# A change to a kernel

A Trainium2 kernel in raw Bass. Each change is traced through the code before it is run; then its result is given, and at the end why.

## The inputs

From the reference program:

~~~python
kernel_name = 'mk_pixart_seq_d1_seqx_r4_340e06'
~~~

The reference program's inputs, by name, type and shape:

~~~text
x: float32 [4, 1024, 256]
cond_1024: float32 [4, 256]
ctx_1024: float32 [4, 77, 256]
mask_BxS2_ik0: int32 [4, 77]
L0_xcond_ln1_g: float32 [256]
L0_xcond_ln1_b: float32 [256]
L0_xcond_ln3_g: float32 [256]
L0_xcond_ln3_b: float32 [256]
L0_xcond_ln2_g: float32 [256]
L0_xcond_ln2_b: float32 [256]
L0_xcond_sa_wq: float32 [256, 256]
L0_xcond_sa_bq: float32 [256]
L0_xcond_sa_wk: float32 [256, 256]
L0_xcond_sa_bk: float32 [256]
L0_xcond_sa_wv: float32 [256, 256]
L0_xcond_sa_bv: float32 [256]
L0_xcond_sa_wo: float32 [256, 256]
L0_xcond_sa_bo: float32 [256]
L0_xcond_ca_wq: float32 [256, 256]
L0_xcond_ca_bq: float32 [256]
L0_xcond_ca_wk: float32 [256, 256]
L0_xcond_ca_bk: float32 [256]
L0_xcond_ca_wv: float32 [256, 256]
L0_xcond_ca_bv: float32 [256]
L0_xcond_ca_wo: float32 [256, 256]
L0_xcond_ca_bo: float32 [256]
L0_xcond_tp_w: float32 [256, 768]
L0_xcond_tp_b: float32 [768]
L0_xcond_w1: float32 [256, 1024]
L0_xcond_b1: float32 [1024]
L0_xcond_w2: float32 [1024, 256]
L0_xcond_b2: float32 [256]
~~~

## The kernel

This version passes the check below. Parts that the changes do not touch are left out, as marked.

~~~python
from contextlib import ExitStack
import concourse.bass as bass
from concourse import mybir
ALU = mybir.AluOpType
ACT = mybir.ActivationFunctionType
AX_X = mybir.AxisListType.X
F32 = mybir.dt.float32
F32R = mybir.dt.float32r
I32 = mybir.dt.int32
P = 128
B, T, D = 4, 1024, 256
NK = 77
NKE = NK + NK % 2
H, HD = 16, 16
# ... lines 15 to 17 left out
HG = 4
NG = H // HG
GW = HG * HD
BG = B * NG
CH = 512
TPC = CH // P
CPB = T // CH
NCH = B * CPB
# ... lines 26 to 31 left out
SCALE = HD ** -0.5
MASKED = -1e30
VW = 2 * HD
ROWS_SPLIT = 4 * HD
ROW_MASK = ROWS_SPLIT
ROWS_SCORE = 96
ROW_MAX = 96
ROWS = 98
# ... lines 40 to 45 left out
def need(eng, sem, value):
    if not isinstance(value, int) or value > 0:
        eng.wait_ge(sem, value)
# ... lines 49 to 56 left out
class Arena:
    def __init__(self, nc, stack, tag):
        self.nc, self.stack, self.tag = nc, stack, tag
    def sb(self, name, shape, dt=F32):
        return self.stack.enter_context(self.nc.sbuf_tensor(f"{self.tag}_{name}", shape, dt))
    def ps(self, name, shape):
        return self.stack.enter_context(self.nc.psum_tensor(f"{self.tag}_{name}", shape, F32))
    def sem(self, name):
        return self.stack.enter_context(self.nc.semaphore(f"{self.tag}_{name}"))
    def sems(self, name, n):
        return [self.sem(f"{name}{i}") for i in range(n)]
def words(ap):
    return ap.bitcast(F32)
def chunked(w):
    return w.rearrange("(c p) n -> p c n", p=P)
def column(v):
# ... lines 73 to 86 stand in the diff
        self.residual_in = [m.sems(f"residual_in{i}_", 2) for i in range(2)]
# ... lines 88 to 95 stand in the diff
        eng.wait_ge(zero, base + 1)
        eng.memset(words(self.rows[i][ROW_MAX:ROWS, :, :, :]), 1.0).then_inc(zero, 1)
    def load_self(self, sp, s, n, par):
        for which in range(2):
# ... lines 100 to 118 stand in the diff
            src = s["attn"].rearrange("(b g) c t p e -> b g c p t e", b=B)[k, g, par]
            sp.dma_start(self.att[par][:, :, g * GW:(g + 1) * GW], src).then_inc(sem, 16)
        sp.dma_start(self.x[par][:, :, :], x_dram[2 * k + par]).then_inc(sem, 16)
        sp.dma_start(self.badd[par][:, :], s["badd"][k][:, row * D:(row + 1) * D].to_broadcast([P, D]))\
            .then_inc(sem, 16)
# ... lines 124 to 131 stand in the diff
    with ExitStack() as stack:
        m = Arena(nc, stack, "setup")
        ctx = m.sb("ctx", [NK, B, D])
        ctxT = m.sb("ctxT", [P, DC, B * NK])
        wk, wv = m.sb("ca_wk", [P, DC, D]), m.sb("ca_wv", [P, DC, D])
        kfull = m.sb("kfull", [P, DC, B * NK])
        khi, klo = (m.sb(n, [P, DC, B * NK], F32R) for n in ("khi", "klo"))
        vaug = m.sb("vaug", [NK, B, H, VW])
        mask_i, mask_f = m.sb("mask_i", [NK, B], I32), m.sb("mask_f", [NK, B])
        maskrow_i = m.sb("maskrow_i", [BG, HG * NK], I32)
# ... lines 142 to 156 left out
        const, zero, own, ctxT_ps, ctxT_sb, k_ps, khi_sb, k_sb, klo_sb, v_ps, ones_sb, v_sb = (
# ... lines 158 to 162 left out
        dve_rows, pool_rows = m.sem("dve_rows"), m.sem("pool_rows")
        block = stack.enter_context(nc.Block())
        @block.sync
        def _(sp):
# ... lines 167 to 186 left out
            for part, src in enumerate((khi, klo)):
                for c in range(DC):
                    dst = s["ck"][part].rearrange("(b c r) k -> c r b k", b=B, c=DC)[c]
                    sp.dma_start(dst, words(src[:, c, :]).rearrange("r (b k) -> r b k", b=B)).then_inc(stored, 16)
            sp.wait_ge(v_sb, B)
            sp.dma_start(s["cv"].rearrange("n k e -> k n e"),
                         vaug.rearrange("k b (g h) e -> k (b g) (h e)", g=NG)).then_inc(stored, 16)
            sp.wait_ge(maskrow_sb, 1)
            sp.dma_start(s["cmask"].rearrange("n u k -> (n u) k"), words(maskrow[:, :])).then_inc(stored, 16)
# ... lines 196 to 200 left out
        def _(pool):
            pool.memset(ident[:, :], 0.0).then_inc(zero, 1)
            pool.memset(half[:, 0, :], EPS).then_inc(const, 1)
            pool.memset(half[:, 1, :], -0.5).then_inc(const, 1)
            pool.wait_ge(zero, 1)
            pool.affine_select(out=ident[:, :], in_=ident[:, :], compare_op=ALU.not_equal, fill=1.0,
                               base=0, pattern=[[-1, P]], channel_multiplier=1).then_inc(const, 1)
            pool.memset(vaug[:, :, :, HD:VW], 1.0).then_inc(ones_sb, 1)
            pool.wait_ge(ones_sb, 1)
# ... lines 210 to 216 stand in the diff
                                   ALU.subtract).then_inc(klo_sb, 1)
        @block.scalar
        def _(act):
            act.dma_start(cond[:, :], a["cond"]).then_inc(cond_in, 16)
            act.dma_start(tpw[:, :, :], chunked(a["tp_w"])).then_inc(tp_in, 16)
            act.dma_start(tprow[:, :], a["tp_b"].rearrange("(u n) -> u n", u=1).to_broadcast([B, 3 * D])).then_inc(tp_in, 16)
            for n, name in enumerate(("sa_bo", "ca_bo", "b2")):
                act.dma_start(brow[:, n * D:(n + 1) * D],
                              a[name].rearrange("(u n) -> u n", u=1).to_broadcast([B, D])).then_inc(tp_in, 16)
# ... lines 226 to 228 left out
            act.activation(sig[:, :], cond[:, :], ACT.Exp, scale=-1.0).then_inc(e_sb, 1)
            for c in range(DC):
                act.wait_ge(k_sb, c + 1)
                act.activation(khi[:, c, :], kfull[:, c, :], ACT.Copy).then_inc(khi_sb, 1)
        @block.tensor
        def _(pe):
# ... lines 235 to 262 left out
            for n in range(3):
                dst = prow[n // 2][0:B, (n % 2) * D:(n % 2 + 1) * D]
# ... lines 265 to 318 left out
        last = dve.bn_stats(stats[:, t, :], x[:, t, :])
# ... lines 320 to 323 left out
        last = dve.bn_aggr(moments[:, t, :], stats[:, t, :])
# ... lines 325 to 331 left out
        last = dve.tensor_scalar(xhat[:, t, :], x[:, t, :], moments[:, t, 0:1], rstd[:, t:t + 1],
                                 ALU.subtract, ALU.mult)
    return last
def turn(pe, banks, tokens, ident, sem):
    for c in range(DC):
        for t in range(TPC):
            last = pe.transpose(banks[c][:, t * P:(t + 1) * P], tokens[:, t, c * P:(c + 1) * P], ident[:, :])
        last.then_inc(sem, 1)
def self_qkv(nc, a, W, s, shared):
    ident, half, col = W["ident"], W["half"], W["col"]
    x_dram = chunk_view(a["x"])
    NQK = 2 * DC
    with ExitStack() as stack:
# ... lines 345 to 348 left out
        full = [m.sb(f"full{i}", [P, NQK, CH]) for i in range(2)]
        hi = [m.sb(f"hi{i}", [P, NQK, CH], F32R) for i in range(2)]
        lo = [m.sb(f"lo{i}", [P, NQK, CH], F32R) for i in range(2)]
        vaug = [m.sb(f"vaug{i}", [P, TPC, H, VW]) for i in range(2)]
        turned = [m.ps(f"turned{c}", [P, CH]) for c in range(DC)]
        qk_ps = [m.ps(f"qk{i}", [P, CH]) for i in range(NQK)]
        v_ps = [m.ps(f"v{i}", [P, 2 * D]) for i in range(TPC // 2)]
        x_in, stored = shared.x_in, shared.qkv_stored
        own, pool_own, ones, stats_done, rstd_done, xhat_done, turned_done, hT_done = (
            m.sem(n) for n in ("own", "pool_own", "ones", "stats_done", "rstd_done", "xhat_done", "turned_done",
# ... lines 359 to 365 stand in the diff
            def step(k, par):
                n = 2 * k + par
                if live(k, par, NCH) and not (isinstance(k, int) and k == 0):
                    sp.wait_ge(xhat_done, n - 1)
                    sp.dma_start(x[par][:, :, :], x_dram[n]).then_inc(x_in[par], 16)
                if isinstance(k, int) and n == NCH + 1:
# ... lines 372 to 375 left out
                if live(k2, p2, NCH):
# ... lines 377 to 379 left out
                    for i in range(NQK):
                        which, c = i // DC, i % DC
                        for part, src in enumerate((hi, lo)):
                            dst = s["qk"][which, part].rearrange("(b c g) q r t -> b c q g r t", b=B, c=DC)
                            sp.dma_start(dst[k2, c, p2], words(src[p2][:, i, :]))\
                                .then_inc(stored[p2], 16)
                    sp.wait_ge(vaug_done, 2 * (n2 + 1))
                    for g in range(NG):
                        dst = s["v"].rearrange("(b g) p t e -> b g p t e", b=B)[k2, g, :, p2 * TPC:(p2 + 1) * TPC, :]
                        sp.dma_start(dst, vaug[p2][:, :, g * HG:(g + 1) * HG, :].rearrange("p t h e -> p t (h e)"))\
                            .then_inc(stored[p2], 16)
            steps(sp, step, NCH + 3, 4, NCH)
        @block.gpsimd
# ... lines 393 to 407 stand in the diff
                    pool.wait_ge(stats_done, n + 1)
                    need(pool, xhat_done, n)
                    rstd_of(pool, moments, rstd, half, pool_own, n + 1).then_inc(rstd_done, 1)
                k2, p2 = back(k, par, 2)
                if live(k2, p2, NCH):
                    n2 = 2 * k2 + p2
                    need(pool, stored[p2], 16 * QKV_STORES * k2)
                    for i in range(NQK):
                        pool.wait_ge(hi_done, NQK * n2 + i + 1)
                        pool.tensor_tensor(lo[p2][:, i, :], full[p2][:, i, :], hi[p2][:, i, :].bitcast(F32),
                                           ALU.subtract).then_inc(lo_done, 1)
            steps(pool, step, NCH + 2, 4, NCH)
        @block.vector
        def _(dve):
            dve.wait_ge(ones, 2)
            def step(k, par):
                n = 2 * k + par
                if live(k, par, NCH):
                    dve.wait_ge(x_in[par], 16 * (k + 1))
                    norm_stats(dve, x[par], stats, moments, own, n + 1).then_inc(stats_done, 1)
# ... lines 428 to 445 left out
        def _(act):
            def step(k, par):
                n = 2 * k + par
                if live(k, par, NCH):
                    for c in range(DC):
# ... lines 451 to 453 left out
                        act.activation(hT[par][:, c, :], turned[c][:, :], ACT.Identity, scale=col[:, 0, c:c + 1],
                                       bias=col[:, 1, c:c + 1]).then_inc(hT_done, 1)
# ... lines 456 to 464 left out
        def _(pe):
            def step(k, par):
# ... lines 467 to 472 left out
                if live(k1, p1, NCH):
# ... lines 474 to 482 left out
                    for t in range(TPC):
# ... lines 484 to 486 left out
                            last = pe.matmul(v_ps[t // 2][:, (t % 2) * D:(t % 2 + 1) * D],
                                             hT[p1][:, c, t * P:(t + 1) * P], W["sa_wv"][:, c, :],
                                             start=(c == 0), stop=(c == DC - 1))
# ... lines 490 to 506 stand in the diff
        self.order = [("max", 0, j) for j in range(tiles)] + [("maxT", 0, 0)] + [("max", 1, j) for j in range(2 * LEAD)]
        for u in range(NU):
            for st in range(KT):
                self.order += [("max", *self.tile(u, st, 0))]
                if st == OUT_STEP:
                    self.order += [("out", u - 1, 0)]
                if st == MAXT_STEP:
                    self.order += [("maxT", u + 1, 0)]
                self.order += [("max", *self.tile(u, st, 1))]
# ... lines 516 to 522 left out
    def at(self, kind, u, j):
        if isinstance(u, int):
            return self.number[kind, u, j], self.number[kind, u, j] % 2
        base = self.number[kind, 4, j] - 4 * self.per_unit
        return base + self.per_unit * u, base % 2
def self_attention(nc, a, W, s, shared):
    ident = W["ident"]
    NMAX = HG * TPC
    NEXP = HG * KT
    NB, EXP_SHIFT = 3, HG * (KT // 2) + 2
    exp_bank = [(i + (i >= EXP_SHIFT)) % NB for i in range(NEXP)]
    with ExitStack() as stack:
        m = Arena(nc, stack, "sa")
        q, kk, v = shared.rows[0:2], shared.rows[2:4], shared.v
        maxima = [m.sb(f"maxima{i}", [P, NMAX]) for i in range(2)]
        maxrows, maxT = m.sb("maxrows", [P, 2, NMAX], F32R), m.sb("maxT", [2 * NMAX, P], F32R)
        zeros, minus = m.sb("zeros", [P, NMAX]), m.sb("minus", [P, NMAX])
        o_sb = m.sb("o_sb", [P, CH])
        inv = m.sb("inv", [P, TPC, HG])
        o_out = [m.sb(f"o_out{i}", [P, TPC, HG, HD]) for i in range(2)]
        NP_ = 4
        probs = [m.sb(f"probs{i}", [P, HG, CH]) for i in range(NP_)]
        slot = [m.ps(f"slot{i}", [P, T]) for i in range(2)]
        s_exp = [m.ps(f"s_exp{i}", [P, CH]) for i in range(NB)]
        o_ps = m.ps("o", [P, CH])
        slots = Slots()
        rows_in, out_done = shared.self_in, m.sems("out_done", 2)
        zero, max_in, filled, emptied, negated, own, s_done, exp_done, pv_done, o_done, inv_done, w_in = (
            m.sem(n) for n in ("zero", "max_in", "filled", "emptied", "negated", "own", "s_done", "exp_done",
                               "pv_done", "o_done", "inv_done", "w_in"))
        block = stack.enter_context(nc.Block())
        @block.sync
        def _(sp):
            def max_rows(u, par, qc):
                sp.wait_ge(emptied, slots.at("maxT", u, 0)[0] + 1)
                rows = words(q[par][ROW_MAX:ROWS, qc, :, :]).rearrange("r h (t p) -> r (h t) p", t=TPC)
                sp.dma_start(rows, words(maxT[:, :])).then_inc(max_in, 16)
# ... lines 560 to 583 left out
            for qc in range(CPB):
                sp.wait_ge(out_done[qc], 16 * BG)
            sp.wait_ge(w_in, 32)
        @block.gpsimd
        def _(pool):
            pool.memset(zeros[:, :], 0.0).then_inc(zero, 1)
            pool.wait_ge(zero, 1)
            def negate(u, qc):
                pool.wait_ge(emptied, slots.at("max", u, NMAX - 1)[0] + 1)
                if not isinstance(u, int) or u > 0:
                    pool.wait_ge(filled, slots.at("maxT", u - 1, 0)[0] + 1)
                pool.tensor_tensor(minus[:, :], zeros[:, :], maxima[qc][:, :], ALU.subtract).then_inc(own, 1)
                pool.wait_ge(own, 2 * u + 1)
                pool.tensor_tensor(maxrows[:, 0, :], minus[:, :], zeros[:, :], ALU.subtract).then_inc(own, 1)
                pool.wait_ge(own, 2 * u + 2)
                pool.tensor_tensor(maxrows[:, 1, :], minus[:, :], maxrows[:, 0, :].bitcast(F32), ALU.subtract)\
                    .then_inc(negated, 1)
            negate(0, 0)
            for name in ("w1", "w2"):
# ... lines 603 to 610 stand in the diff
        @block.tensor
        def _(pe):
            def take(kind, u, j):
                number, which = slots.at(kind, u, j)
                need(pe, emptied, number - 1)
                return slot[which]
            def score_max(u, par, qc, j):
                h, t = j // TPC, j % TPC
                dst = take("max", u, j)
                tile = q[par][0:ROWS_SCORE, qc, h, t * P:(t + 1) * P]
                for c in range(CPB):
                    last = pe.matmul(dst[:, c * CH:(c + 1) * CH], tile, kk[par][0:ROWS_SCORE, c, h, :],
                                     start=True, stop=True)
                last.then_inc(filled, 1)
            def turn_max(u):
                pe.wait_ge(negated, u + 1)
                pe.transpose(take("maxT", u, 0)[0:2 * NMAX, 0:P],
                             maxrows[:, :, :].bitcast(F32).rearrange("p r j -> p (r j)"), ident[:, :])\
                    .then_inc(filled, 1)
            def turn_out(u):
                pe.wait_ge(o_done, u + 1)
                dst = take("out", u, 0)
# ... lines 633 to 635 left out
            def values(u, par, st):
# ... lines 637 to 642 left out
                last.then_inc(pv_done, 1)
            def prologue():
                pe.wait_ge(rows_in[0], SELF_LOADS)
# ... lines 646 to 651 left out
            def step(k, par):
                n = 2 * k + par
                more = live(k, par, BG - 1)
                k1, p1 = back(k, par, -1)
                for qc in range(CPB):
                    u = CPB * n + qc
                    next_par, next_qc = (par, 1) if qc == 0 else (1 - par, 0)
                    pe.wait_ge(max_in, 16 * (u + 1))
                    for st in range(KT):
# ... lines 661 to 668 stand in the diff
                                    if more or qc == 0:
                                        score_max(u + 1, next_par, next_qc, j)
                                elif more:
                                    if qc == 0 and j == NMAX:
                                        pe.wait_ge(rows_in[1 - par], SELF_LOADS * (k1 + 1))
                                    score_max(u + 2, 1 - par, qc, j - NMAX)
                            if h == 1:
                                if st > 0:
                                    values(u, par, st - 1)
# ... lines 678 to 687 left out
        def _(act):
# ... lines 689 to 702 left out
        def _(dve):
            def item(kind, u, j):
                number, which = slots.at(kind, u, j)
                dve.wait_ge(filled, number + 1)
                return slot[which]
            def reduce(u, qc, j):
                dve.tensor_reduce(maxima[qc][:, j:j + 1], item("max", u, j)[:, :], AX_X, ALU.max).then_inc(emptied, 1)
            def take_max(u):
                need(dve, max_in, 16 * u)
                dve.tensor_copy(maxT[:, :], item("maxT", u, 0)[0:2 * NMAX, 0:P]).then_inc(emptied, 1)
# ... lines 713 to 717 left out
            def scale_out(u, qc, k_):
                if not isinstance(u, int) or u > 0:
                    dve.wait_ge(emptied, slots.at("out", u - 1, 0)[0] + 1)
                sums = item("out", u, 0)[:, 0:CH].rearrange("p (t h e) -> p t h e", t=TPC, h=HG)
                dve.reciprocal(inv[:, :, :], sums[:, :, :, HD]).then_inc(inv_done, 1)
                dve.wait_ge(inv_done, u + 1)
                need(dve, out_done[qc], 16 * k_)
                dve.tensor_tensor(o_out[qc][:, :, :, :], sums[:, :, :, 0:HD],
                                  inv.rearrange("p t (h e) -> p t h e", e=1).to_broadcast([P, TPC, HG, HD]),
                                  ALU.mult).then_inc(emptied, 1)
# ... lines 728 to 754 left out
class Residual:
    def __init__(self, m, W, s, shared, x_dram, wo, row, gain):
        self.W, self.s, self.shared, self.x_dram, self.wo, self.row, self.gain = W, s, shared, x_dram, wo, row, gain
# ... lines 758 to 763 left out
        self.turned = [m.ps(f"turned{c}", [P, CH]) for c in range(DC)]
# ... lines 765 to 767 left out
            m.sem(n) for n in ("own", "pool_own", "attT_ps", "attT_sb", "wo_done", "xb_done", "y_done", "stats_done",
                               "rstd_done", "xhat_done", "hT_ps", "hT_sb"))
# ... lines 770 to 815 left out
    def take_h(self, act, k, par, used, count):
        n = 2 * k + par
        need(act, used, count)
        for c in range(DC):
            act.wait_ge(self.hT_ps, DC * n + c + 1)
            act.activation(self.hT[par][:, c, :], self.turned[c][:, :], ACT.Identity,
                           scale=self.W["col"][:, self.gain, c:c + 1],
                           bias=self.W["col"][:, self.gain + 1, c:c + 1]).then_inc(self.hT_sb, 1)
    def add_norm(self, dve, k, par, free):
# ... lines 825 to 834 left out
        norm_stats(dve, self.y[par], self.stats, self.moments, self.own, n + 1).then_inc(self.stats_done, 1)
# ... lines 836 to 840 left out
def cross_q(nc, a, W, s, shared):
    col = W["col"]
    with ExitStack() as stack:
        m = Arena(nc, stack, "cq")
        r = Residual(m, W, s, shared, chunk_view(a["x"]), W["sa_wo"], 0, 2)
        full = [m.sb(f"full{i}", [P, DC, CH]) for i in range(2)]
        hi = [m.sb(f"hi{i}", [P, DC, CH], F32R) for i in range(2)]
        lo = [m.sb(f"lo{i}", [P, DC, CH], F32R) for i in range(2)]
# ... lines 849 to 855 stand in the diff
            def step(k, par):
                n = 2 * k + par
                if live(k, par, NCH):
                    r.load(sp, k, par)
                k1, p1 = back(k, par, 1)
                if live(k1, p1, NCH):
                    n1 = 2 * k1 + p1
                    sp.wait_ge(r.y_done, n1 + 1)
                    sp.dma_start(s["x1"][n1], r.y[p1][:, :, :]).then_inc(y_stored[p1], 16)
# ... lines 865 to 872 stand in the diff
                    sp.wait_ge(hi_done, DC * (n2 + 1))
                    sp.wait_ge(lo_done, DC * (n2 + 1))
                    for c in range(DC):
                        for part, src in enumerate((hi, lo)):
                            dst = s["cq"][part].rearrange("(b c g) q r t -> b c q g r t", b=B, c=DC)
                            sp.dma_start(dst[k2, c, p2], words(src[p2][:, c, :]))\
                                .then_inc(stored[p2], 16)
            steps(sp, step, NCH + 3, 4, NCH)
            for par in range(2):
# ... lines 882 to 891 stand in the diff
                k2, p2 = back(k, par, 2)
                if live(k2, p2, NCH):
                    n2 = 2 * k2 + p2
                    need(pool, stored[p2], CQ_STORES * k2)
                    for i in range(DC):
                        pool.wait_ge(hi_done, DC * n2 + i + 1)
                        pool.tensor_tensor(lo[p2][:, i, :], full[p2][:, i, :], hi[p2][:, i, :].bitcast(F32),
                                           ALU.subtract).then_inc(lo_done, 1)
# ... lines 900 to 903 left out
        def _(pe):
# ... lines 905 to 924 left out
        def _(act):
# ... lines 926 to 940 left out
        def _(dve):
            def free(k, par):
                need(dve, y_stored[par], 16 * k)
            def step(k, par):
                k2, p2 = back(k, par, 2)
                if live(k2, p2, NCH):
                    n2 = 2 * k2 + p2
                    need(dve, lo_done, DC * (n2 - 1))
                    for i in range(DC):
                        dve.wait_ge(q_done, DC * n2 + i + 1)
                        dve.tensor_scalar(full[p2][:, i, :], q_ps[i][:, :], col[:, 9, i:i + 1], None,
                                          ALU.add).then_inc(full_done, 1)
                if live(k, par, NCH):
                    r.add_norm(dve, k, par, free)
            steps(dve, step, NCH + 2, 4, NCH)
def cross_attention(nc, a, W, s, shared):
    ident = W["ident"]
# ... lines 958 to 979 stand in the diff
            with eng.Fori(1, B - 1) as b:
                step(b)
            step(B - 1)
        def there(b, unit):
# ... lines 984 to 1014 stand in the diff
                        sp.wait_ge(out_done[qc], 16 * NG)
                        shared.load_residual(sp, s, s["x1"], 1, 0, qc)
            batches(sp, step)
            store(B - 1, UB - 1)
            for qc in range(CPB):
# ... lines 1020 to 1056 stand in the diff
                u = UB * b + unit
                pe.wait_ge(o_done, u + 1)
                need(pe, out_ready, u)
# ... lines 1060 to 1093 stand in the diff
            values(B - 1, UB - 1)
# ... lines 1095 to 1162 stand in the diff
    with ExitStack() as stack:
        m = Arena(nc, stack, "mlp")
        r = Residual(m, W, s, shared, s["x1"], W["ca_wo"], 1, 4)
        row2 = [m.sb(f"row2_{i}", [P, D]) for i in range(2)]
        yb = [m.sb(f"yb{i}", [P, TPC, D]) for i in range(2)]
        hidden = [m.sb(f"hidden{i}", [P, FC, CH]) for i in range(2)]
        res = [m.sb(f"res{i}", [P, TPC, D]) for i in range(2)]
        w1_ps = [m.ps(f"w1_{i}", [P, CH]) for i in range(2)]
        w2_ps = [m.ps(f"w2_{i}", [P, 2 * D]) for i in range(2)]
        row_in, stored = m.sems("row_in", 2), m.sems("stored", 2)
        w1_done, hidden_done, w2_done, yb_done, res_done = (
            m.sem(n) for n in ("w1_done", "hidden_done", "w2_done", "yb_done", "res_done"))
# ... lines 1175 to 1177 left out
        def _(sp):
# ... lines 1179 to 1193 left out
        def _(pool):
# ... lines 1195 to 1205 left out
        def _(pe):
# ... lines 1207 to 1274 left out
def build(nc, a, out):
# ... lines 1276 to 1289 left out
    with ExitStack() as stack:
        def sb(name, shape):
            return stack.enter_context(nc.sbuf_tensor(name, shape, F32))
        W = {n: sb(n, [P, DC, D]) for n in ("sa_wq", "sa_wk", "sa_wv", "sa_wo", "ca_wq", "ca_wo")}
        W |= {"w1": sb("w1", [P, DC, FF]), "w2": sb("w2", [P, FC, D]), "b1": sb("b1", [P, FC]),
              "col": sb("col", [P, 10, DC]), "ident": sb("ident", [P, P]), "half": sb("half", [P, 2, TPC])}
        shared = Shared(Arena(nc, stack, "shared"))
# ... lines 1297 to 1321 left out
~~~

## The check

Each version is built for the chip and then run in the instruction-level simulator with its race detector on. The run must end, and the outputs must be finite and agree with the reference within bounds. A version can fail by a data race, a semaphore race, a deadlock, NaN or inf, wrong values, a read of memory that it has not written, or a refusal by the build. The simulator fills memory that was never written with NaN and refuses most reads of bytes that still belong to an earlier tile.

## Change 1, to the kernel above

~~~diff
--- before.py
+++ after.py
@@ -73,14 +73,15 @@
     return v.rearrange("(c p) -> p c", p=P)
 class Shared:
     def __init__(self, m):
-        self.rows = [m.sb(f"rows{i}", [ROWS, CPB, HG, CH], F32R) for i in range(4)]
+        self.rows = [m.sb(f"rows{i}", [P, CPB, HG, CH], F32R) for i in range(4)]
         self.v = [m.sb(f"v{i}", [P, KT, HG, VW]) for i in range(2)]
         self.self_in, self.qkv_stored = m.sems("self_in", 2), m.sems("qkv_stored", 2)
-        self.ck = [m.sb(f"ck{i}", [ROWS, HG, NKE], F32R) for i in range(NG)]
+        self.cq = [r[:, :, 0, :] for r in self.rows]
+        self.ck = [m.sb(f"ck{i}", [P, 2, NK], F32R) for i in range(NG)]
         self.cv = [m.sb(f"cv{i}", [P, HG, VW]) for i in range(NG)]
-        self.mask = [m.sb(f"mask{i}", [NK, 1]) for i in range(NG)]
-        self.cross_in = [m.sems(f"cross_in{i}_", CPB) for i in range(NG)]
-        self.context_in, self.cq_stored = m.sems("context_in", NG), m.sems("cq_stored", 2)
+        self.mask = [m.sb(f"mask{i}", [P, NK]) for i in range(NG)]
+        self.cross_in = m.sems("cross_in", NG)
+        self.cq_stored = m.sems("cq_stored", 2)
         self.att = [m.sb(f"att{i}", [P, TPC, D]) for i in range(2)]
         self.x, self.x_in = [m.sb(f"x{i}", [P, TPC, D]) for i in range(2)], m.sems("x_in", 2)
         self.badd = [m.sb(f"badd{i}", [P, D]) for i in range(2)]
@@ -88,8 +89,6 @@
     def constant_q(self, eng, zero, base, i):
         need(eng, zero, base)
         eng.memset(words(self.rows[i][ROWS_SPLIT:ROWS_SCORE, :, :, :]), 0.0).then_inc(zero, 1)
-        eng.wait_ge(zero, base + 1)
-        eng.memset(words(self.rows[i][ROW_MASK:ROW_MASK + 1, :, :, :]), 1.0).then_inc(zero, 1)
     def constant_k(self, eng, zero, base, i):
         need(eng, zero, base)
         eng.memset(words(self.rows[i][ROWS_SPLIT:ROWS_SCORE, :, :, :]), 0.0).then_inc(zero, 1)
@@ -100,19 +99,16 @@
             stack_rows(sp, s["qk"][which], n, which, self.rows[2 * which + par], self.self_in[par])
         sp.dma_start(self.v[par][:, :, :, :].rearrange("p t h e -> p t (h e)"), s["v"][n])\
             .then_inc(self.self_in[par], 16)
-    def load_cross_q(self, sp, s, b, g, qc):
-        stack_rows(sp, s["cq"], NG * b + g, 0, self.rows[g], self.cross_in[g][qc], range(qc, qc + 1))
-    def load_cross_kv(self, pool, s, b, g):
-        n, sem = NG * b + g, self.context_in[g]
-        for lo in range(2):
-            for half in range(2):
-                src = s["ck"][lo].rearrange("(n h e) k -> n e h k", n=BG, h=HG)[n]
-                row = (2 * half + lo) * HD
-                pool.dma_start(words(self.ck[g][row:row + HD, :, 0:NK]), src).then_inc(sem, 16)
-        pool.dma_start(words(self.ck[g][ROW_MASK:ROW_MASK + 1, :, 0:NK]),
-                       s["cmask"][n].rearrange("n (h k) -> n h k", h=HG)).then_inc(sem, 16)
-        pool.dma_start(self.mask[g][:, :], s["cmask"][n][:, 0:NK].rearrange("n k -> k n")).then_inc(sem, 16)
-        pool.dma_start(self.cv[g][0:NK, :, :].rearrange("k h e -> k (h e)"), s["cv"][n]).then_inc(sem, 16)
+    def load_cross(self, sp, s, b, g):
+        n, sem = NG * b + g, self.cross_in[g]
+        for copy in range(2):
+            at = slice(copy * GW, (copy + 1) * GW)
+            sp.dma_start(words(self.cq[g][at, :, :]), s["cq"][copy][n].rearrange("c r t -> r c t")).then_inc(sem, 16)
+            for part in range(2):
+                src = s["ck"][part].rearrange("(n r) k -> n r k", r=GW)[n]
+                sp.dma_start(words(self.ck[g][at, part, :]), src).then_inc(sem, 16)
+        sp.dma_start(self.mask[g][:, :], s["cmask"][n][:, 0:NK].to_broadcast([P, NK])).then_inc(sem, 16)
+        sp.dma_start(self.cv[g][0:NK, :, :].rearrange("k h e -> k (h e)"), s["cv"][n]).then_inc(sem, 16)
     def load_residual(self, sp, s, x_dram, row, k, par):
         sem = self.residual_in[row][par]
         for g in range(NG):
@@ -124,8 +120,7 @@
 CQ_STORES = 16 * 2 * DC
 QKV_STORES = 2 * 2 * DC + NG
 SELF_LOADS = 16 * (2 * 4 * CPB + 1)
-CROSS_Q_LOADS = 16 * 4
-CROSS_KV_LOADS = 16 * 7
+CROSS_LOADS = 16 * 8
 RESIDUAL_LOADS = 16 * (NG + 2)
 def setup(nc, a, W, s, shared):
     ident, half = W["ident"], W["half"]
@@ -210,7 +205,7 @@
             for i in range(2):
                 shared.constant_k(pool, pool_rows, 2 * i, 2 + i)
             shared.constant_q(pool, pool_rows, 4, 1)
-            pool.wait_ge(pool_rows, 6)
+            pool.wait_ge(pool_rows, 5)
             for c in range(DC):
                 pool.wait_ge(khi_sb, c + 1)
                 pool.tensor_tensor(klo[:, c, :], kfull[:, c, :], khi[:, c, :].bitcast(F32),
@@ -359,7 +354,6 @@
                                "hT_done"))
         qk_done, hi_done, full_done, lo_done, v_done, vaug_done = (
             m.sem(n) for n in ("qk_done", "hi_done", "full_done", "lo_done", "v_done", "vaug_done"))
-        zero = m.sem("zero")
         block = stack.enter_context(nc.Block())
         @block.sync
         def _(sp):
@@ -393,15 +387,10 @@
         def _(pool):
             for i in range(2):
                 pool.memset(vaug[i][:, :, :, HD:VW], 1.0).then_inc(ones, 1)
-            pool.wait_ge(ones, 2)
             for g in range(NG):
-                need(pool, zero, 3 * g)
-                pool.memset(words(shared.ck[g][:, :, :]), 0.0).then_inc(zero, 1)
-                pool.wait_ge(zero, 3 * g + 1)
-                pool.memset(words(shared.ck[g][ROW_MAX:ROWS, :, :]), 1.0).then_inc(zero, 1)
-                pool.wait_ge(zero, 3 * g + 2)
-                pool.memset(shared.cv[g][:, :, :], 0.0).then_inc(zero, 1)
-            pool.wait_ge(zero, 3 * NG)
+                pool.wait_ge(ones, 2 + g)
+                pool.memset(shared.cv[g][:, :, :], 0.0).then_inc(ones, 1)
+            pool.wait_ge(ones, 2 + NG)
             def step(k, par):
                 n = 2 * k + par
                 if live(k, par, NCH):
@@ -490,17 +479,12 @@
                         if t % 2:
                             last.then_inc(v_done, 1)
             steps(pe, step, NCH + 1, 4, NCH)
-def stack_rows(sp, dram, n, which, dst, sem, chunks=range(CPB)):
+def stack_rows(sp, dram, n, which, dst, sem):
     for block in range(4):
         lo = block // 2 if which == 0 else block % 2
-        for c in chunks:
+        for c in range(CPB):
             src = dram[lo].rearrange("n c (h e) t -> n c e h t", h=HG)[n, c]
             sp.dma_start(words(dst[block * HD:(block + 1) * HD, c, :, :]), src).then_inc(sem, 16)
-def split_max(dve, maxima, rows, own, count):
-    dve.tensor_scalar(rows[:, 0, :], maxima[:, :], -1.0, None, ALU.mult).then_inc(own, 1)
-    dve.wait_ge(own, count)
-    return dve.scalar_tensor_tensor(rows[:, 1, :], maxima[:, :], -1.0, rows[:, 0, :].bitcast(F32),
-                                    ALU.mult, ALU.subtract)
 class Slots:
     def __init__(self):
         tiles = HG * TPC
@@ -603,8 +587,6 @@
                 pool.dma_start(W[name][:, :, :], chunked(a[name])).then_inc(w_in, 16)
             def step(k, par):
                 for qc in range(CPB):
-                    if isinstance(k, int) and k == 0:
-                        shared.load_cross_kv(pool, s, 0, CPB * par + qc)
                     if live(k, par, BG - 1) or qc == 0:
                         negate(CPB * (2 * k + par) + qc + 1, 1 - qc)
             steps(pool, step, BG, 2, BG - 2)
@@ -661,8 +643,8 @@
                         for h in range(HG):
                             i = HG * st + h
                             need(pe, exp_done, NEXP * u + i + 1 - reuse(i, exp_bank))
-                            pe.matmul(s_exp[exp_bank[i]][:, :], kk[par][:, st // TPC, h, st % TPC * P:(st % TPC + 1) * P],
-                                      q[par][:, qc, h, :], start=True, stop=True).then_inc(s_done, 1)
+                            pe.matmul(s_exp[exp_bank[i]][:, :], kk[par][0:ROWS, st // TPC, h, st % TPC * P:(st % TPC + 1) * P],
+                                      q[par][0:ROWS, qc, h, :], start=True, stop=True).then_inc(s_done, 1)
                             if h in (0, 3):
                                 j = 2 * (st + LEAD) + h // 3
                                 if j < NMAX:
@@ -849,7 +831,7 @@
         q_ps = [m.ps(f"q{i}", [P, CH]) for i in range(DC)]
         stored, q_done, hi_done, full_done, lo_done = (
             shared.cq_stored, m.sem("q_done"), m.sem("hi_done"), m.sem("full_done"), m.sem("lo_done"))
-        y_stored, mask_rows = m.sems("y_stored", 2), m.sem("mask_rows")
+        y_stored = m.sems("y_stored", 2)
         block = stack.enter_context(nc.Block())
         @block.sync
         def _(sp):
@@ -865,8 +847,7 @@
                 if isinstance(k, int) and n == NCH + 1:
                     for first in range(2):
                         sp.wait_ge(stored[first], CQ_STORES)
-                    for qc in range(CPB):
-                        shared.load_cross_q(sp, s, 0, 0, qc)
+                    shared.load_cross(sp, s, 0, 0)
                 k2, p2 = back(k, par, 3)
                 if live(k2, p2, NCH):
                     n2 = 2 * k2 + p2
@@ -882,10 +863,6 @@
                 sp.wait_ge(y_stored[par], 16 * NCH // 2)
         @block.gpsimd
         def _(pool):
-            for i in range(2):
-                need(pool, mask_rows, i)
-                pool.memset(words(shared.rows[2 + i][ROW_MASK:ROW_MASK + 1, :, :, :]), 1.0).then_inc(mask_rows, 1)
-            pool.wait_ge(mask_rows, 2)
             def step(k, par):
                 if live(k, par, NCH):
                     r.pool_add(pool, k, par)
@@ -958,22 +935,23 @@
     UB = NG * CPB
     with ExitStack() as stack:
         m = Arena(nc, stack, "ca")
-        q, kk, v, mask = shared.rows, shared.ck, shared.cv, shared.mask
-        maxima = [m.sb(f"maxima{i}", [P, HG, TPC]) for i in range(2)]
-        maxrows, maxT = m.sb("maxrows", [P, 2, HG * TPC], F32R), m.sb("maxT", [2 * HG * TPC, P], F32R)
+        q, k_rows, v, mask = shared.cq, shared.ck, shared.cv, shared.mask
+        blocks, half_blocks = m.sb("blocks", [P, HG]), m.sb("half_blocks", [P, 2 * HG])
+        kk = [m.sb(f"k{i}", [P, 2, HG, NKE], F32R) for i in range(NG)]
+        probs = [m.sb(f"probs{i}", [P, TPC, HG, NK]) for i in range(2 * CPB)]
+        maxima = [m.sb(f"maxima{i}", [P, TPC, HG]) for i in range(2)]
+        probsT = [m.sb(f"probsT{i}", [P, HG, CH]) for i in range(2)]
         o_sb = m.sb("o_sb", [P, CH])
         inv = m.sb("inv", [P, TPC, HG])
         o_out = [m.sb(f"o_out{i}", [P, TPC, HG, HD]) for i in range(2)]
-        probs = [m.sb(f"probs{i}", [P, HG, CH]) for i in range(2)]
-        s_max = [m.ps(f"s_max{i}", [P, TPC, P]) for i in range(2)]
-        s_exp = [m.ps(f"s_exp{i}", [P, CH]) for i in range(2)]
-        o_ps = [m.ps(f"o{i}", [P, CH]) for i in range(2)]
-        mT, oT = m.ps("mT", [P, CH]), m.ps("oT", [P, CH])
-        rows_in, context_in, out_done = shared.cross_in, shared.context_in, m.sems("out_done", 2)
-        zero, max_in, scored, reduced, negated, own, maxT_done, maxT_sb = (
-            m.sem(n) for n in ("zero", "max_in", "scored", "reduced", "negated", "own", "maxT_done", "maxT_sb"))
-        s_done, exp_done, pv_done, o_done, oT_done, inv_done, out_ready = (
-            m.sem(n) for n in ("s_done", "exp_done", "pv_done", "o_done", "oT_done", "inv_done", "out_ready"))
+        s_ps = [m.ps(f"s{i}", [P, CH]) for i in range(TPC)]
+        turned = [m.ps(f"turned{i}", [P, CH]) for i in range(2)]
+        o_ps, oT = m.ps("o", [P, CH]), m.ps("oT", [P, CH])
+        loads_in, out_done = shared.cross_in, m.sems("out_done", 2)
+        zero, own, blocks_sb, k_sb, scored, masked, reduced, centred, exp_done = (
+            m.sem(n) for n in ("zero", "own", "blocks_sb", "k_sb", "scored", "masked", "reduced", "centred", "exp_done"))
+        turned_done, probsT_done, pv_done, o_done, oT_done, inv_done, out_ready = (
+            m.sem(n) for n in ("turned_done", "probsT_done", "pv_done", "o_done", "oT_done", "inv_done", "out_ready"))
         block = stack.enter_context(nc.Block())
         def batches(eng, step):
             step(0)
@@ -984,31 +962,22 @@
             return not isinstance(b, int) or 0 <= b * UB + unit < NU
         @block.sync
         def _(sp):
-            def max_rows(b, unit):
-                g, qc = unit // CPB % NG, unit % CPB
-                sp.wait_ge(maxT_sb, UB * b + unit + 1)
-                rows = words(q[g][ROW_MAX:ROWS, qc, :, :]).rearrange("r h (t p) -> r (h t) p", t=TPC)
-                sp.dma_start(rows, words(maxT[:, :])).then_inc(max_in, 16)
             def store(b, unit):
-                g, qc = unit // CPB % NG, unit % CPB
+                qc = unit % CPB
                 sp.wait_ge(out_ready, UB * b + unit + 1)
                 dst = s["attn"][NG * b + unit // CPB, qc]
                 sp.dma_start(dst.rearrange("t p e -> p t e"), o_out[qc].rearrange("p t h e -> p t (h e)"))\
                     .then_inc(out_done[qc], 16)
-            for qc in range(CPB):
-                shared.load_cross_q(sp, s, 0, 1, qc)
-            max_rows(0, 0)
+            shared.load_cross(sp, s, 0, 1)
             for par in range(2):
                 sp.wait_ge(shared.cq_stored[par], CQ_STORES * NCH // 2)
             def step(b):
                 for unit in range(UB):
                     qc = unit % CPB
-                    if there(b, unit + 1):
-                        max_rows(b, unit + 1)
-                    if there(b, unit + 2 * CPB):
+                    if qc == 0 and there(b, unit + 2 * CPB):
                         g = unit // CPB + 2
-                        need(sp, pv_done, UB * b + unit - 2 * CPB + 1)
-                        shared.load_cross_q(sp, s, b + g // NG, g % NG, qc)
+                        need(sp, pv_done, UB * b + unit - 2 * CPB + 2)
+                        shared.load_cross(sp, s, b + g // NG, g % NG)
                     if there(b, unit - 1):
                         store(b, unit - 1)
                     if isinstance(b, int) and b == B - 1 and unit // CPB == 2:
@@ -1020,37 +989,68 @@
                 sp.wait_ge(out_done[qc], 16 * BG)
         @block.gpsimd
         def _(pool):
+            for g in range(NG):
+                pool.memset(words(kk[g][:, :, :, NK:NKE]), 0.0).then_inc(zero, 1)
+                pool.wait_ge(zero, g + 1)
+            for par in range(2):
+                pool.wait_ge(shared.cq_stored[par], CQ_STORES * NCH // 2)
             for i in range(2):
-                need(pool, zero, i)
-                pool.memset(probs[i][:, :, :], 0.0).then_inc(zero, 1)
+                pool.memset(probsT[i][:, :, :], 0.0).then_inc(zero, 1)
+                pool.wait_ge(zero, NG + i + 1)
+            pool.wait_ge(blocks_sb, 1)
+            def spread(b, g):
+                pool.wait_ge(loads_in[g], CROSS_LOADS * (b + 1))
+                need(pool, scored, TPC * CPB * (NG * b + g - NG + 1))
+                for part in range(2):
+                    pool.tensor_tensor(kk[g][:, part, :, 0:NK],
+                                       k_rows[g][:, part, :].bitcast(F32).rearrange("p (h k) -> p h k", h=1)
+                                       .to_broadcast([P, HG, NK]),
+                                       blocks.rearrange("p (h k) -> p h k", k=1).to_broadcast([P, HG, NK]),
+                                       ALU.mult).then_inc(k_sb, 1)
+            def centre(b, unit):
+                u, buf = UB * b + unit, unit % (2 * CPB)
+                pool.wait_ge(reduced, u + 1)
+                tile = probs[buf].rearrange("p t h k -> p (t h) k")
+                pool.tensor_tensor(tile, tile, maxima[unit % 2].rearrange("p t (h k) -> p (t h) k", k=1)
+                                   .to_broadcast([P, TPC * HG, NK]), ALU.subtract).then_inc(centred, 1)
+            spread(0, 0)
+            centre(0, 0)
+            spread(0, 1)
             def step(b):
-                if there(b, UB):
-                    for g in range(NG):
-                        pool.wait_ge(pv_done, UB * b + CPB * (g + 1))
-                        shared.load_cross_kv(pool, s, b + 1, g)
+                for unit in range(UB):
+                    if there(b, unit + 1):
+                        centre(b, unit + 1)
+                    if unit % CPB == 1 and there(b, unit + 3):
+                        g = unit // CPB + 2
+                        spread(b + g // NG, g % NG)
             batches(pool, step)
         @block.tensor
         def _(pe):
-            def score_max(b, unit, h):
-                g, qc = unit // CPB % NG, unit % CPB
-                need(pe, reduced, HG * (UB * b + unit) + h - 1)
+            def scores(b, unit, t):
+                g, qc, u = unit // CPB % NG, unit % CPB, UB * b + unit
+                if qc == 0 and t == 0:
+                    pe.wait_ge(k_sb, 2 * (NG * b + unit // CPB + 1))
+                need(pe, masked, TPC * (u - 1) + t + 1)
+                for part in range(2):
+                    last = pe.matmul(s_ps[t][:, 0:HG * NKE], q[g][:, qc, t * P:(t + 1) * P],
+                                     kk[g][:, part, :, :].rearrange("p h k -> p (h k)"),
+                                     start=(part == 0), stop=(part == 1))
+                last.then_inc(scored, 1)
+            def turn_probs(b, unit, h):
+                u = UB * b + unit
+                if h == 0:
+                    pe.wait_ge(exp_done, u + 1)
+                need(pe, probsT_done, HG * u + h - 1)
                 for t in range(TPC):
-                    last = pe.matmul(s_max[h % 2][:, t, 0:NKE],
-                                     q[g][0:ROWS_SCORE, qc, h, t * P:(t + 1) * P],
-                                     kk[g][0:ROWS_SCORE, h, :], start=True, stop=True)
-                last.then_inc(scored, 1)
-            def turn_max(b, unit):
-                pe.wait_ge(negated, UB * b + unit + 1)
-                need(pe, maxT_sb, UB * b + unit)
-                pe.transpose(mT[0:2 * HG * TPC, 0:P], maxrows[:, :, :].bitcast(F32).rearrange("p r j -> p (r j)"),
-                             ident[:, :]).then_inc(maxT_done, 1)
+                    last = pe.transpose(turned[h % 2][0:NK, t * P:(t + 1) * P],
+                                        probs[unit % (2 * CPB)][:, t, h, :], ident[:, :])
+                last.then_inc(turned_done, 1)
             def values(b, unit):
-                g, qc = unit // CPB % NG, unit % CPB
-                u = UB * b + unit
-                need(pe, o_done, u - 1)
-                pe.wait_ge(exp_done, HG * (u + 1))
+                g, qc, u = unit // CPB % NG, unit % CPB, UB * b + unit
+                need(pe, o_done, u)
+                pe.wait_ge(probsT_done, HG * (u + 1))
                 for h in range(HG):
-                    last = pe.matmul(o_ps[qc][h * VW:(h + 1) * VW, :], v[g][:, h, :], probs[qc][:, h, :],
+                    last = pe.matmul(o_ps[h * VW:(h + 1) * VW, :], v[g][:, h, :], probsT[qc][:, h, :],
                                      start=True, stop=True, tile_position=(0, h * VW))
                 last.then_inc(pv_done, 1)
             def turn_out(b, unit):
@@ -1060,34 +1060,17 @@
                 for t in range(TPC):
                     last = pe.transpose(oT[:, t * P:(t + 1) * P], o_sb[:, t * P:(t + 1) * P], ident[:, :])
                 last.then_inc(oT_done, 1)
-            pe.wait_ge(context_in[0], CROSS_KV_LOADS)
             for unit in range(2):
-                pe.wait_ge(rows_in[0][unit], CROSS_Q_LOADS)
-                for h in range(HG):
-                    score_max(0, unit, h)
-                if unit == 0:
-                    turn_max(0, 0)
+                for t in range(TPC):
+                    scores(0, unit, t)
             def step(b):
                 for unit in range(UB):
-                    u = UB * b + unit
-                    g, qc = unit // CPB, unit % CPB
-                    ahead = unit + 2
-                    pe.wait_ge(max_in, 16 * (u + 1))
-                    if there(b, ahead):
-                        ga = ahead // CPB
-                        pe.wait_ge(rows_in[ga % NG][qc], CROSS_Q_LOADS * (b + ga // NG + 1))
-                        if qc == 0:
-                            pe.wait_ge(context_in[ga % NG], CROSS_KV_LOADS * (b + ga // NG + 1))
                     for h in range(HG):
-                        need(pe, exp_done, HG * u + h - 1)
-                        pe.matmul(s_exp[h % 2][0:NK, :], kk[g][:, h, 0:NK], q[g][:, qc, h, :],
-                                  start=True, stop=True).then_inc(s_done, 1)
-                        if there(b, ahead):
-                            score_max(b, ahead, h)
+                        if there(b, unit + 2):
+                            scores(b, unit + 2, h)
+                        turn_probs(b, unit, h)
                         if h == 0 and there(b, unit - 1):
                             values(b, unit - 1)
-                        if h == 1 and there(b, unit + 1):
-                            turn_max(b, unit + 1)
                         if h == 2 and there(b, unit - 1):
                             turn_out(b, unit - 1)
             batches(pe, step)
@@ -1095,68 +1078,75 @@
             turn_out(B - 1, UB - 1)
         @block.scalar
         def _(act):
-            def take_max(b, unit):
+            def exponentials(b, unit):
                 u = UB * b + unit
-                act.wait_ge(maxT_done, u + 1)
-                need(act, max_in, 16 * u)
-                act.activation(maxT[:, :], mT[0:2 * HG * TPC, 0:P], ACT.Copy).then_inc(maxT_sb, 1)
+                act.wait_ge(centred, u + 1)
+                tile = probs[unit % (2 * CPB)].rearrange("p t h k -> p (t h k)")
+                act.activation(tile, tile, ACT.Exp, scale=SCALE).then_inc(exp_done, 1)
             def take_out(b, unit):
                 u = UB * b + unit
                 act.wait_ge(pv_done, u + 1)
                 need(act, oT_done, u)
-                act.activation(o_sb[:, :], o_ps[unit % 2][:, :], ACT.Copy).then_inc(o_done, 1)
-            take_max(0, 0)
-            act.wait_ge(zero, 2)
+                act.activation(o_sb[:, :], o_ps[:, :], ACT.Copy).then_inc(o_done, 1)
+            act.wait_ge(zero, NG + 2)
+            exponentials(0, 0)
             def step(b):
                 for unit in range(UB):
                     u = UB * b + unit
-                    g, qc = unit // CPB, unit % CPB
                     need(act, pv_done, u - 1)
-                    if qc == 0:
-                        act.wait_ge(context_in[g], CROSS_KV_LOADS * (b + 1))
                     for h in range(HG):
-                        act.wait_ge(s_done, HG * u + h + 1)
-                        act.activation(probs[qc][0:NK, h, :], s_exp[h % 2][0:NK, :], ACT.Exp, scale=SCALE,
-                                       bias=mask[g][:, 0:1]).then_inc(exp_done, 1)
+                        act.wait_ge(turned_done, HG * u + h + 1)
+                        act.activation(probsT[unit % 2][0:NK, h, :], turned[h % 2][0:NK, :], ACT.Copy)\
+                            .then_inc(probsT_done, 1)
                         if h == 1 and there(b, unit - 1):
                             take_out(b, unit - 1)
                         if h == 1 and there(b, unit + 1):
-                            take_max(b, unit + 1)
+                            exponentials(b, unit + 1)
             batches(act, step)
             take_out(B - 1, UB - 1)
         @block.vector
         def _(dve):
-            def reduce(b, unit, h):
-                dve.wait_ge(scored, HG * (UB * b + unit) + h + 1)
-                dve.tensor_reduce(maxima[unit % 2][:, h, :], s_max[h % 2][:, :, 0:NK], AX_X, ALU.max).then_inc(reduced, 1)
-            def negate(b, unit):
+            dve.tensor_reduce(half_blocks[:, :], ident.rearrange("p (x e) -> p x e", e=HD), AX_X, ALU.max).then_inc(own, 1)
+            dve.wait_ge(own, 1)
+            dve.tensor_tensor(blocks[:, :], half_blocks[:, 0:HG], half_blocks[:, HG:2 * HG], ALU.max).then_inc(blocks_sb, 1)
+            def add_mask(b, unit, t):
+                g, u = unit // CPB % NG, UB * b + unit
+                dve.wait_ge(scored, TPC * u + t + 1)
+                if t == 0:
+                    need(dve, turned_done, HG * (u - 2 * CPB + 1))
+                dve.tensor_tensor(probs[unit % (2 * CPB)][:, t, :, :],
+                                  s_ps[t][:, 0:HG * NKE].rearrange("p (h k) -> p h k", h=HG)[:, :, 0:NK],
+                                  mask[g].rearrange("p (h k) -> p h k", h=1).to_broadcast([P, HG, NK]),
+                                  ALU.add).then_inc(masked, 1)
+            def reduce(b, unit):
                 u = UB * b + unit
-                dve.wait_ge(reduced, HG * (u + 1))
-                need(dve, maxT_done, u)
-                split_max(dve, maxima[unit % 2].rearrange("p h t -> p (h t)"), maxrows, own, u + 1).then_inc(negated, 1)
+                dve.wait_ge(masked, TPC * (u + 1))
+                need(dve, centred, u - 1)
+                dve.tensor_reduce(maxima[unit % 2][:, :, :], probs[unit % (2 * CPB)][:, :, :, :], AX_X, ALU.max)\
+                    .then_inc(reduced, 1)
             def scale_out(b, unit):
-                u = UB * b + unit
+                u, qc = UB * b + unit, unit % CPB
                 dve.wait_ge(oT_done, u + 1)
+                need(dve, out_ready, u)
                 sums = oT.rearrange("p (t h e) -> p t h e", t=TPC, h=HG)
                 dve.reciprocal(inv[:, :, :], sums[:, :, :, HD]).then_inc(inv_done, 1)
                 dve.wait_ge(inv_done, u + 1)
-                need(dve, out_done[unit % 2], 16 * (NG * b + unit // CPB))
-                dve.tensor_tensor(o_out[unit % 2][:, :, :, :], sums[:, :, :, 0:HD],
+                need(dve, out_done[qc], 16 * (NG * b + unit // CPB))
+                dve.tensor_tensor(o_out[qc][:, :, :, :], sums[:, :, :, 0:HD],
                                   inv.rearrange("p t (h e) -> p t h e", e=1).to_broadcast([P, TPC, HG, HD]),
                                   ALU.mult).then_inc(out_ready, 1)
             for unit in range(2):
-                for h in range(HG):
-                    reduce(0, unit, h)
-                negate(0, unit)
+                for t in range(TPC):
+                    add_mask(0, unit, t)
+                reduce(0, unit)
             def step(b):
                 for unit in range(UB):
-                    for h in range(HG):
-                        if there(b, unit + 2):
-                            reduce(b, unit + 2, h)
-                        if h == 3 and there(b, unit - 1):
-                            scale_out(b, unit - 1)
                     if there(b, unit + 2):
-                        negate(b, unit + 2)
+                        for t in range(TPC):
+                            add_mask(b, unit + 2, t)
+                        reduce(b, unit + 2)
+                    if there(b, unit - 1):
+                        scale_out(b, unit - 1)
             batches(dve, step)
             scale_out(B - 1, UB - 1)
 def mlp(nc, a, W, s, shared, out):
~~~

### Trace

1. The hunks in order.
   - `Shared`: `rows` grow to P partitions; `cq` aliases `rows[g][:, :, 0, :]`; `ck` is [P, 2, NK]; `mask` is [P, NK]; there is one `cross_in` per g and no `context_in`.
   - `constant_q` loses its second memset.
   - `load_cross` replaces two loaders. `CROSS_LOADS` is 16*8.
   - Setup: Pool waits `pool_rows` for 5.
   - `self_qkv`: the `zero` semaphore and `ck` memsets go; `cv` memsets count on `ones`.
   - `stack_rows` loses `chunks`, and `split_max` goes.
   - Self attention: the kv loads go, and the exp matmul is sliced to `0:ROWS`.
   - `cross_q`: the mask rows go; its tail calls `load_cross(sp, s, 0, 0)`.
   - Cross attention is rewritten: token-major scores, in-place softmax in `probs`, transposes into `probsT`, eight PSUM tensors.

2. Setup counts. `constant_k` runs with bases 0 and 2, two increments each, giving 4. `constant_q` with base 4 adds one, giving 5, and the wait asks for 5. The setup DVE lines around `dve_rows` are left out, so nothing is concluded about them.

3. Are unwritten rows of `rows` read in self attention? Rows 0..63 come from `stack_rows`, 64..95 are zeroed, and 96..97 are the max rows or ones. `score_max` reads 0:96 and the exp matmul now reads `0:ROWS`, which is 98. Rows 98..127 stay unread there. The dropped mask row met a zero `kk` row, so no value changes.

4. `ones` in `self_qkv`: 2 memsets, then Pool waits 2+g before the g-th `cv` memset, with a final wait of 6. DVE's `wait_ge(ones, 2)` can be met only by the first two increments, because the third is issued after Pool has itself seen 2. No semaphore race follows.

5. `load_cross` contents. Per copy there is one cq DMA and two ck DMAs, giving 6; mask and cv make 8, so 128. Rows 0..63 of `cq` hold q hi and 64..127 hold q lo; both halves of `ck` hold k hi in part 0 and k lo in part 1. Accumulating both parts gives (hi+lo)(hi+lo). All 128 `ck` rows are written, so removing the memset leaves no NaN. `cv` rows 77..127 are still zero.

6. `blocks`: reducing `ident` by 16 columns gives 1 where p//16 == x. The max of x and x+4 gives 1 where (p//16)%4 == h. Row copy*64 + h*16 + e belongs to head h, so `spread` is block diagonal. The pad column 77 is memset before `k_sb`, with `zero` waited.

7. Could early writes in cross attention hit `cross_q` buffers whose stores are still in flight? `sp` ends `cross_q` with `y_stored` waited, but hi/lo stores may be outstanding. Before the `cq_stored` waits, Pool writes only pads in `kk`, and DVE writes `blocks` and `half_blocks`. These lie in about the first 48 + 4*2496 = 10032 bytes of the arena. In `cross_q`, Residual's two `y` buffers (8192) and `full` (8192) precede `hi`, so it starts past 16384. `probsT` is memset after the 256-count waits; `probs` is written only after `spread`, also after them. The suspicion does not hold.

8. Space. `ca` takes about 9984 (kk) + 19712 (probs) + 16384 (probsT) + 4.3K, about 50 KiB. Shared is about 98 KB and W about 30 KB if FF is 1024. That is well under 208 KiB. PSUM: 4 + 2 + 1 + 1 = 8 banks. A score tile is 4*78 = 312 fp32, inside one bank and even.

9. PSUM ordering. `scores(u,t)` waits `masked` for 4(u-1)+t+1, exactly the read of the same bank by unit u-1. `turn_probs(u,h)` waits `probsT_done` for 4u+h-1, which covers h-2 on the same `turned` bank. `values(u)` waits `o_done` u; `turn_out` waits `out_ready` u. No two engines share a bank unordered.

10. SBUF reuse. `probs` has four buffers: `add_mask(u,0)` waits `turned_done` 4(u-3), so u=4 waits 4, the transposes of unit 0. `maxima`: `reduce(u)` waits `centred` u-1, meaning unit u-2 is centred. `probsT[u%2]`: ACT waits `pv_done` u-1, meaning `values(u-2)` finished. `inv` waits `out_ready` u, and `o_out` waits 16 per earlier store.

11. `kk[g]` reuse: `spread` for group n waits `scored` 8(n-3). For n=4 that is 8, both units of group 0. PE waits `k_sb` 2(n+1), two increments per group.

12. Reloads: `sp` at even u loads group (u+4)/2 after `pv_done` u-2. At u=4, group 4 reuses buffer 0, and `pv_done` 2 covers units 0 and 1. That chain runs back through `probsT_done`, `turned_done`, `exp_done`, `centred`, `reduced`, `masked` and `scored`, so the mask, cq, ck and cv reads are all ordered. DVE never waits `cross_in` directly, but Pool waits 128(b+1), then `k_sb`, PE and `scored` carry the order.

13. Deadlock, first trips. Pool: spread 0, centre 0 (needs `reduced` 1), spread 1. PE scores units 0 and 1 from group 0, the latter after `masked` 1..4; DVE supplies both. PE step 0 needs `k_sb` 4 for unit 2, from spread 1. ACT does exponentials 0, then at h=1 exponentials 1, after PE's second transposes. DVE step 0 adds mask for unit 2 and needs `centred` 1 for its reduce, already given. Pool step 1 does centre 2 and spread group 2 (loaded at sp step 0); PE needs it at step 2.

14. Middle trip u=8: PE `scores(10)` waits `k_sb` 12; group 5 was spread at Pool step 7 and loaded at sp step 6 after `pv_done` 4. `values(7)` waits `probsT_done` 32 and `o_done` 7, given in ACT step 7. ACT `take_out(7)` at h=1 waits `pv_done` 8, issued at PE h=0. PE `turn_out(7)` at h=2 waits `o_done` 8 and `out_ready` 7, from DVE step 7. Nothing circles back.

15. Last trip u=31: `there` stops scores, spreads and centres beyond 31. `values(30)` and `turn_out(30)` run inside; the tails handle unit 31 on PE, ACT, DVE and sp. Totals match.

16. Operands. Pool touches only SBUF; the exp is in place on SBUF; DVE `add_mask` has one PSUM input. Both operands of the `scores` matmul are F32R, written by DMA or memset through `words` or by a Pool op with an F32R output, as `lo` is. The transposes are fp32, those in `turn_probs` with 77-row outputs. ACT fills only rows 0:77 of `probsT`; the rest is zeroed, and ACT waits `zero` for 6.

17. Values. Mask is added before the scale, so masked entries become about -2.5e29 under Exp, which is 0, while unmasked ones add 0. The maximum is now exact and subtracted in fp32. `inv` uses column HD of `cv`, the ones column, as before.

18. Weighing. No race, starvation or unwritten read was found. The riskiest new access is the overlap of early `ca` writes with `cross_q` stores, closed by `pool.wait_ge(shared.cq_stored[par], CQ_STORES * NCH // 2)` ahead of `probsT` and `spread`. The remaining risk is in unseen setup lines (`dve_rows`) and in broadcast forms. The forecast is a pass.

Verdict before the run: it passes the check (chance of passing: 85 in 100).

### Result

The version passed the check.

## Why change 1 passed

A near version read memory that it had not written, or went out of bounds:

~~~text
RuntimeError: Attempt to read data for sbuf tensor shared_rows2 (id: 20) accessed memory that's partially uninitialized
~~~

From that version to this one:

~~~diff
--- before.py
+++ after.py
@@ -644,6 +644,6 @@
                             i = HG * st + h
                             need(pe, exp_done, NEXP * u + i + 1 - reuse(i, exp_bank))
-                            pe.matmul(s_exp[exp_bank[i]][:, :], kk[par][:, st // TPC, h, st % TPC * P:(st % TPC + 1) * P],
-                                      q[par][:, qc, h, :], start=True, stop=True).then_inc(s_done, 1)
+                            pe.matmul(s_exp[exp_bank[i]][:, :], kk[par][0:ROWS, st // TPC, h, st % TPC * P:(st % TPC + 1) * P],
+                                      q[par][0:ROWS, qc, h, :], start=True, stop=True).then_inc(s_done, 1)
                             if h in (0, 3):
                                 j = 2 * (st + LEAD) + h // 3
~~~

The easiest place to break was the growth of `self.rows` from `[ROWS, CPB, HG, CH]` to `[P, CPB, HG, CH]`. Cross attention needs 128 rows for `self.cq`, but self attention uses the same buffers. There `stack_rows` fills rows 0 to 63, the constants fill 64 to 95, and the maxima or ones fill 96 and 97. No printed line writes rows 98 to 127 before self attention reads the buffers.

The old exp matmul took every partition with `kk[par][:, ...]` and `q[par][:, qc, h, :]`. That was safe while the tensor had `ROWS` = 98 partitions. After the growth the same slice means 128. This version writes `kk[par][0:ROWS, ...]` and `q[par][0:ROWS, ...]`, so the contraction stays on the 98 written rows.

The near version differs only in that slice, and its run stopped on `shared_rows2`, "partially uninitialized". `kk` is `shared.rows[2:4]`, so that tensor is `kk[0]`; the message names no instruction, but the exp matmul is the only line that differs.

The deciding rule comes from the message: a matmul read that covers unwritten bytes is refused.

In cross attention the full 128 rows are legal, since `load_cross` fills 0 to 63 and 64 to 127 through its two copies.

On a chip. No chip run of this version is shown, and a pass in the simulator leaves that open.

The trace in hindsight. The forecast was right. Step 3 decided it: it lists the written rows and says "Rows 98..127 stay unread there", which the near version's message bears out. Step 18 ranked the early cross-attention writes as riskiest, while the tested weak point was the slice in step 3. Step 7 rested on left-out `Residual` lines for the two `y` buffers: `full` alone is 8192 bytes, less than the 10032 or so written early. Step 2 left the `dve_rows` side open, step 8 assumed FF, and step 17 relied on mask lines not printed. The pass settles these doubts: the space, since the version was built for the chip, and, for the simulator only, the setup constants, the broadcast forms and the absence of deadlock.

To carry over. When a shared buffer gains partitions for one phase, find every full-partition slice `[:, ...]` of it and its aliases in the other phases, and check that each is bounded to the rows written before that read.
